# A change to a kernel

A Trainium2 kernel in raw Bass. Each change is traced through the code before it is run; then its result is given, and at the end why.

## The inputs

From the reference program:

~~~python
kernel_name = 'mk_metaformer_d1_conv_nchw256_r4_8d0fac'
~~~

The reference program's inputs, by name, type and shape:

~~~text
x: float32 [4, 64, 16, 16]
L0_conv_w_off: float32 [27, 64, 3, 3]
L0_conv_b_off: float32 [27]
L0_conv_w_dcn: float32 [64, 64, 3, 3]
L0_ffn_Wg: float32 [64, 8]
L0_ffn_bg: float32 [8]
L0_ffn_W1: float32 [8, 64, 256]
L0_ffn_b1: float32 [8, 256]
L0_ffn_W2: float32 [8, 256, 64]
L0_ffn_b2: float32 [8, 64]
~~~

## The kernel

This version passes the check below. Parts that the changes do not touch are left out, as marked.

~~~python
from contextlib import ExitStack
import concourse.bass as bass
from concourse import mybir
F32 = mybir.dt.float32
F32R = mybir.dt.float32r
I32 = mybir.dt.int32
U32 = mybir.dt.uint32
ACT = mybir.ActivationFunctionType
ALU = mybir.AluOpType
P = 128
NB, C, H, W = 4, 64, 16, 16
HW = H * W
NT = HW // P
KS = 3
TAPS = KS * KS
OM = 3 * TAPS
O = 64
E, HID = 8, 256
HC = HID // P
PAIRS = E // 2
ST = HW // P
RPT = P // W
HP, WP = H + 2, W + 2
GROUP = 3
UNITS = TAPS // GROUP
# ... lines 26 to 37 stand in the diff
             t1=(43, 47, 47, 51), stack=(54, 54, 54, 58), gate=(58, 59, 58, 62), logits=(60, 66, 60, 64),
             weights=(70, 71, 70, 76), spread0=(74, 74, 74, 81), spread1=(77, 78, 81, 83), xn=(-31, -33, -34, -33),
             fold=(110, 110, 114, 97))
ACT_AT = dict(hi=0, hats=(-11, -20, -20, -20), conv=(-26, -30, -30, -31), value=(-17, -23, -17, -19),
              half=(37, 39, 40, 40), stack=(54, 54, 54, 58), gate=(58, 56, 56, 61), tanh=(64, 66, 64, 70),
              weights=(69, 70, 70, 75), spread0=(73, 74, 74, 79), spread1=(77, 79, 78, 83), pad=(-42, -34, -35, -34))
DVE_AT = dict(lo=4, positions=(-18, -24, -24, -24), value=(-13, -19, -14, -15),
              product=(0, 0, 0, -12, -13, -14, -12, -13, -14, -12, -13, -14, -6, -7, -8, -6, -7, -8, -12, -13, -14,
                  -7, -14, -15, -13, -8, -9, -9, -3, -10, -7, -8, -9, -7, -8, -13), residual=(41, 41, 40, 41),
              stats=(46, 44, 44, 48), norm=(48, 51, 51, 55), top=(60, 64, 64, 68), gates=(64, 66, 66, 70),
# ... lines 48 to 61 stand in the diff
    return [b for b in range(first, NB) if BEATS * b + offsets[b] == beat]
def setup_due(beat, name):
    return [i for i in range(len(V_PIECES)) if SETUP_AT.get(f"{name}{i}") == beat]
def taps_due(beat, offset):
    slot, rest = divmod(beat - offset, TAP_BEATS)
    return [slot] if rest == 0 and 0 <= slot < SLOTS else []
def pieces_due(beat, offset):
    offsets = (offset,) * NB if isinstance(offset, int) else offset
    return [(b, piece) for b in range(1, NB) for piece in range(len(V_PIECES))
            if BEATS * b + offsets[b] + VALUE_STEP * piece == beat]
# ... lines 72 to 74 left out
def products_due(beat, offset):
    offsets = (offset,) * SLOTS if isinstance(offset, int) else offset
    return [slot for slot in range(GROUP, SLOTS) if TAP_BEATS * slot + offsets[slot] == beat]
def on_pool(u, j):
    return j in POOL_TILES[u]
def made(slot, pool):
    if slot < GROUP:
        return slot + 1
    if pool:
# ... lines 84 to 94 stand in the diff
    with ctx:
        def sb(name, shape, dt=F32):
            return ctx.enter_context(nc.sbuf_tensor(name, shape, dt))
        def ps(name):
            return ctx.enter_context(nc.psum_tensor(name, [P, 512], F32))
        def sem(name):
            return ctx.enter_context(nc.semaphore(name))
        xt = sb("xt", [P, NB * NT, C])
# ... lines 103 to 112 stand in the diff
        b2_col = sb("b2_col", [P, PAIRS])
        w2_sb = sb("w2_sb", [P, E, HC, O])
# ... lines 115 to 123 stand in the diff
        sel = sb("sel", [2 * E, PAIRS, 2 * O], F32R)
        grid = sb("grid", [P, W])
        eight = sb("eight", [P, E])
# ... lines 127 to 133 left out
        base = sb("base", [P, NT, OM])
# ... lines 135 to 139 left out
        xn1_hl = sb("xn1_hl", [P, NB * NT, 2 * C], F32R)
# ... lines 141 to 151 left out
        at = sb("at", [P, AT_RING, NT, GROUP, HW])
        a_hi = sb("a_hi", [P, A_RING, ST, HW], F32R)
        a_lo = sb("a_lo", [P, A_RING, ST, HW], F32R)
        v_hl = sb("v_hl", [P, NB, ST, TAPS, 2 * O], F32R)
        c1 = sb("c1", [O, 2, HW])
        c2 = sb("c2", [O, 2, HW])
        t1 = sb("t1", [O, NB, HW])
        st2 = sb("st2", [P, NT, 6])
# ... lines 160 to 170 stand in the diff
        topf = sb("topf", [P, NT, 2])
        diff = sb("diff", [P, NT])
        tanh_d = sb("tanh_d", [P, NT])
        pw = sb("pw", [P, NT, 2])
        onehot = sb("onehot", [P, NT, 2, E])
        gated = sb("gated", [P, NT, 2, E])
        wd = sb("wd", [P, NT, E])
# ... lines 178 to 184 stand in the diff
        bank_t = [ps("bank_t0"), ps("bank_t1")]
        bank_o = ps("bank_o")
        bank_p = ps("bank_p")
# ... lines 188 to 206 stand in the diff
        om_done, om_saved, omT, pos_ready, tanh_done, dist_ready, hats_ready, haty_ready = (
            sem(n) for n in ("om_done", "om_saved", "omT", "pos_ready", "tanh_done", "dist_ready", "hats_ready", "haty_ready"))
        v_done, v_hi, v_lo = sem("v_done"), sem("v_hi"), sem("v_lo")
        at_dve, at_pool = sem("at_dve"), sem("at_pool")
        tap_T, tap_hi, tap_lo, tap_mm = sem("tap_T"), sem("tap_hi"), sem("tap_lo"), sem("tap_mm")
        lo_half, t1_ready, t1T, var2, rstd2, xn2_ready, xn2T, x2s_ready = (
            sem(n) for n in ("lo_half", "t1_ready", "t1T", "var2", "rstd2", "xn2_ready", "xn2T", "x2s_ready"))
        lg_done, lg_saved, lgT, logit_ready, diff_ready, tanh_d_done, wd_ready, wdT, wt_ready, spread_done, spread_ready = (
            sem(n) for n in ("lg_done", "lg_saved", "lgT", "logit_ready", "diff_ready", "tanh_d_done", "wd_ready", "wdT", "wt_ready",
                             "spread_done", "spread_ready"))
        h_done, h_ready, y_done, tmp_ready, ya_ready, fold_done, fin_ready, stored = (
            sem(n) for n in ("h_done", "h_ready", "y_done", "tmp_ready", "ya_ready", "fold_done", "fin_ready", "stored"))
# ... lines 219 to 221 left out
        def _(sp):
            sp.dma_start(xt[:, 0:NT, :], x_tok[:, 0:NT, :]).then_inc(ld_xt0, 16)
            sp.dma_start(xt[:, NT:, :], x_tok[:, NT:, :]).then_inc(ld_xt1, 16)
# ... lines 225 to 244 stand in the diff
            sp.wait_ge(stored, 16 * NB)
        @block.gpsimd
        def _(pool):
            pool.memset(ident[:, :], 0.0).then_inc(pool_const, 1)
            pool.wait_ge(pool_const, 1)
            pool.affine_select(out=ident[:, :], in_=ident[:, :], compare_op=ALU.not_equal, fill=1.0, base=0,
                               pattern=[[-1, P]], channel_multiplier=1).then_inc(pool_const, 1)
            pool.memset(power[:, :], -0.5).then_inc(pool_const, 1)
            pool.iota(pidx[:, :], pattern=[[0, 1]], base=0, channel_multiplier=1).then_inc(pool_const, 1)
            pool.iota(grid[:, :], pattern=[[1, W]], base=0, channel_multiplier=0,
                      allow_small_or_imprecise_dtypes=True).then_inc(pool_const, 1)
            pool.iota(tapyx[:, 0:TAPS], pattern=[[1, KS], [0, KS]], base=-1, channel_multiplier=0,
                      allow_small_or_imprecise_dtypes=True).then_inc(pool_const, 1)
            pool.iota(tapyx[:, TAPS:], pattern=[[0, KS], [1, KS]], base=-1, channel_multiplier=0,
                      allow_small_or_imprecise_dtypes=True).then_inc(pool_const, 1)
            pool.memset(xpad[:, :, :, :].bitcast(F32), 0.0).then_inc(pool_const, 1)
            def rstd(var, src, dst, n, ready):
                pool.wait_ge(var, n)
                pool.wait_ge(pool_const, 3)
                pool.tensor_tensor(dst, src, power[:, 0:src.shape[1]], ALU.pow).then_inc(ready, 1)
            rstd(var1, ve1[:, 0:NT], rs1[:, 0:NT], 1, rstd1)
            pool.memset(sel_f[:, :, :, :], 0.0).then_inc(pool_chain, 1)
# ... lines 267 to 273 stand in the diff
            def product(u, taps=(0, GROUP)):
                b, g = divmod(u, UNITS)
                if b == 0:
# ... lines 277 to 281 left out
                if u >= AT_RING:
                    pool.wait_ge(tap_T, GROUP * (u - AT_RING + 1))
                k0, k1 = (g * GROUP + k for k in taps)
                shape = [P, k1 - k0, H, W]
                for j in range(NT):
                    if on_pool(u, j):
                        last = pool.tensor_tensor(
                            at[:, u % AT_RING, j, taps[0]:taps[1], :].rearrange("p k (y x) -> p k y x", x=W),
                            haty[:, b % 2, j, k0:k1, :].unsqueeze(3).broadcast_to(shape),
                            hats[:, b % 2, j, TAPS + k0:TAPS + k1, :].unsqueeze(2).broadcast_to(shape), ALU.mult)
                        last.then_inc(at_pool, 1)
            pool.wait_ge(pos_ready, 1)
            pool.tensor_tensor(dist[:, 1, :, :], pos[:, 0, 1, 0:2 * TAPS].unsqueeze(2).broadcast_to([P, 2 * TAPS, W]),
                               grid[:, :].unsqueeze(1).broadcast_to([P, 2 * TAPS, W]), ALU.subtract).then_inc(dist_ready, 1)
            pool.wait_ge(mask_ready, 1)
            pool.wait_ge(hats_ready, 1)
            pool.tensor_tensor(haty[:, 0, 1, :, :], hats[:, 0, 1, 0:TAPS, :],
                               mask[:, 0, 1, :].unsqueeze(2).broadcast_to([P, TAPS, H]), ALU.mult).then_inc(hats0_ready[1], 1)
            for k in range(GROUP):
                product(0, (k, k + 1))
            pool.iota(eight[:, :], pattern=[[1, E]], base=0, channel_multiplier=0,
                      allow_small_or_imprecise_dtypes=True).then_inc(eight_ready, 1)
            def distances(b):
                pool.wait_ge(pos_ready, b + 1)
                pool.wait_ge(hats_ready, b)
                pool.tensor_tensor(dist[:, :, :, :],
                                   pos[:, b % 2, :, 0:2 * TAPS].unsqueeze(3).broadcast_to([P, NT, 2 * TAPS, W]),
                                   grid[:, :].unsqueeze(1).unsqueeze(1).broadcast_to([P, NT, 2 * TAPS, W]),
                                   ALU.subtract).then_inc(dist_ready, 1)
            def masked_hats(b):
                pool.wait_ge(tanh_done, b + 1)
                pool.tensor_scalar(mask[:, b % 2, :, :], tanh_m[:, b % 2, :, :], 0.5, 0.5, ALU.mult, ALU.add).then_inc(mask_ready, 1)
                pool.wait_ge(mask_ready, b + 1)
                pool.wait_ge(hats_ready, b + 1)
                pool.tensor_tensor(haty[:, b % 2, :, :, :], hats[:, b % 2, :, 0:TAPS, :],
                                   mask[:, b % 2, :, :].unsqueeze(3).broadcast_to([P, NT, TAPS, H]), ALU.mult).then_inc(haty_ready, 1)
            for beat in range(LAST_BEAT + 1):
                for b in due(beat, POOL_AT["haty"], 1):
                    masked_hats(b)
                for b in due(beat, POOL_AT["dist"], 1):
# ... lines 322 to 332 stand in the diff
                    if 0 < j < PAIRS - (b == NB - 1):
                        pool.wait_ge(tmp_ready, PAIRS * b + j + 1)
                        if j > 1:
                            pool.wait_ge(ya_ready, (PAIRS - 1) * b + j - 1)
# ... lines 337 to 339 left out
                        pool.tensor_tensor(ya[:, j - 1, :], prev, tmp[:, j, :], ALU.add).then_inc(ya_ready, 1)
        @block.scalar
        def _(act):
            for half in range(2):
                act.dma_start(woff_raw[half * C:(half + 1) * C, :, :], w_off).then_inc(ld_woff, 16)
            act.wait_ge(pool_const, 3)
            act.activation(tanh_d[:, 0:1], power[:, 0:1], ACT.Gelu).then_inc(act_chain, 1)
            chain = [1]
            def chained(ins):
                chain[0] += 1
                ins.then_inc(act_chain, 1)
                act.wait_ge(act_chain, chain[0])
            def pad_image(b, bank, col):
                act.wait_ge(xn1T, b + 1)
                act.wait_ge(pool_const, CONSTS)
                act.activation(xpad[:, b, 1:1 + H, 1:1 + W],
                               bank[:, col:col + HW].rearrange("p (y x) -> p y x", x=W), ACT.Copy).then_inc(xpad_ready, 1)
                act.activation(xflat[:, b, :], bank[:, col:col + HW], ACT.Copy).then_inc(xflat_ready, 1)
            def save_offsets(b):
                act.wait_ge(om_done, b + 1)
                bank = bank_h[0] if b == 0 else bank_p
                act.activation(om_sb[:, b % 2, :], bank[0:2 * OM, 0:HW], ACT.Copy).then_inc(om_saved, 1)
            def hat_steps(b):
# ... lines 363 to 365 left out
                first = NT - 1 if b == 0 else 0
                chained(act.activation(adist[:, first:, :, :], dist[:, first:, :, :], ACT.Abs))
                act.activation(hats[:, b % 2, first:, :, :], adist[:, first:, :, :], ACT.Relu, bias=1.0, scale=-1.0).then_inc(hats_ready, 1)
            def value_hi(b, piece):
                st, k0, n = V_PIECES[piece]
                bank = V0_BANKS[piece] if b == 0 else bank_p
                act.wait_ge(v_done, len(V_PIECES) * b + piece + 1)
                act.activation(v_hl[:, b, st, k0:k0 + n, 0:O], bank[:, 0:n * O].rearrange("p (k o) -> p k o", o=O),
                               ACT.Copy).then_inc(v_hi, 1)
            act.wait_ge(ld_wdcn, 32)
            act.activation(wdcn_hi[:, :, :], wdcn_raw[:, :, :], ACT.Copy).then_inc(wdcn_hi_ready, 1)
            pad_image(0, bank_p, 0)
# ... lines 378 to 381 left out
            for beat in range(LAST_BEAT + 1):
                for slot in taps_due(beat, ACT_AT["hi"]):
                    act.wait_ge(tap_T, slot + 1)
                    if slot >= A_RING:
                        act.wait_ge(tap_mm, slot - A_RING + 1)
                    act.activation(a_hi[:, slot % A_RING, :, :].rearrange("p s t -> p (s t)"), t_bank(slot)[:, :],
# ... lines 388 to 397 stand in the diff
                for b in due(beat, ACT_AT["hats"], 1):
                    hat_steps(b)
                for b in due(beat, ACT_AT["tanh"]):
                    act.wait_ge(diff_ready, b + 1)
                    act.activation(tanh_d[:, :], diff[:, :], ACT.Tanh, scale=0.5).then_inc(tanh_d_done, 1)
                for b in due(beat, ACT_AT["half"]):
# ... lines 404 to 406 left out
                    act.activation(c1[:, b % 2, :], bank_o[O:2 * O, 0:HW], ACT.Copy).then_inc(lo_half, 1)
                for b in due(beat, ACT_AT["conv"], 1):
                    save_offsets(b)
                for b, piece in pieces_due(beat, ACT_AT["value"]):
                    value_hi(b, piece)
# ... lines 412 to 422 stand in the diff
                for half in range(2):
                    for b in due(beat, ACT_AT[f"spread{half}"]):
                        if b == NB - 1:
                            continue
                        act.wait_ge(spread_done, 2 * b + half + 1)
                        if b >= 2:
# ... lines 429 to 444 stand in the diff
            def chained(ins):
                chain[0] += 1
                ins.then_inc(dve_chain, 1)
                dve.wait_ge(dve_chain, chain[0])
            def norm_stats(tiles, ready):
                for t in tiles:
                    last = dve.bn_stats(st1[:, t, :], xt[:, t, :])
                chained(last)
                for t in tiles:
                    last = dve.bn_aggr(mv1[:, t, :], st1[:, t, :])
                chained(last)
                a, z = tiles[0], tiles[-1] + 1
                dve.tensor_scalar(ve1[:, a:z], mv1[:, a:z, 1], LN_C_EPS, None, ALU.add).then_inc(ready, 1)
            def norm_apply(tiles, n):
                dve.wait_ge(rstd1, n)
                for t in tiles:
                    last = dve.tensor_scalar(xn1[:, t, :], xt[:, t, :], mv1[:, t, 0:1], rs1[:, t:t + 1], ALU.subtract, ALU.mult)
                chained(last)
            def norm_split(tiles):
                a, z = tiles[0], tiles[-1] + 1
                chained(dve.tensor_copy(xn1_hl[:, a:z, 0:C], xn1[:, a:z, :]))
                dve.tensor_tensor(xn1_hl[:, a:z, C:], xn1[:, a:z, :], xn1_hl[:, a:z, 0:C].bitcast(F32),
                                  ALU.subtract).then_inc(xn1_ready, 1)
            def make_base():
                dve.wait_ge(pool_const, 7)
                dve.tensor_scalar(prow_i[:, :], pidx[:, :], W.bit_length() - 1, None, ALU.arith_shift_right)
                chained(dve.tensor_scalar(pcol_i[:, :], pidx[:, :], W - 1, None, ALU.bitwise_and))
                dve.tensor_copy(prow[:, :], prow_i[:, :])
                chained(dve.tensor_copy(pcol[:, :], pcol_i[:, :]))
                chained(dve.tensor_scalar(tapyx[:, 0:TAPS], tapyx[:, 0:TAPS], prow[:, 0:1], None, ALU.add))
# ... lines 475 to 480 left out
            def add_bias():
                dve.wait_ge(ld_boff, 16)
                dve.tensor_tensor(base[:, :, :], base[:, :, :], boff_bc[:, :].unsqueeze(1).broadcast_to([P, NT, OM]),
                                  ALU.add).then_inc(base_ready, 1)
            def positions(b):
# ... lines 486 to 488 left out
                dve.tensor_tensor(pos[:, b % 2, :, :], bank_p[:, 0:NT * 2 * OM].rearrange("p (j m) -> p j m", j=NT)[:, :, OM:],
                                  pos_a[:, :, :], ALU.add).then_inc(pos_ready, 1)
            def hats_0():
# ... lines 492 to 497 left out
                dve.tensor_scalar(mask[:, 0, :, :], tanh_m[:, 0, :, :], 0.5, 0.5, ALU.mult, ALU.add).then_inc(mask_ready, 1)
                dve.wait_ge(mask_ready, 1)
                dve.tensor_tensor(haty[:, 0, 0, :, :], hats[:, 0, 0, 0:TAPS, :],
                                  mask[:, 0, 0, :].unsqueeze(2).broadcast_to([P, TAPS, H]), ALU.mult).then_inc(hats0_ready[0], 1)
            def product(slot):
# ... lines 503 to 510 left out
                if u >= AT_RING:
                    dve.wait_ge(tap_T, GROUP * (u - AT_RING + 1))
                for j in range(NT):
                    if not on_pool(u, j):
                        dve.tensor_tensor(
                            at[:, u % AT_RING, j, slot % GROUP, :].rearrange("p (y x) -> p y x", x=W),
                            haty[:, b % 2, j, k, :].unsqueeze(2).broadcast_to([P, H, W]),
                            hats[:, b % 2, j, TAPS + k, :].unsqueeze(1).broadcast_to([P, H, W]), ALU.mult).then_inc(at_dve, 1)
            def value_lo(b, piece):
                st, k0, n = V_PIECES[piece]
                bank = V0_BANKS[piece] if b == 0 else bank_p
                dve.wait_ge(v_hi, len(V_PIECES) * b + piece + 1)
                dve.tensor_tensor(v_hl[:, b, st, k0:k0 + n, O:], bank[:, 0:n * O].rearrange("p (k o) -> p k o", o=O),
                                  v_hl[:, b, st, k0:k0 + n, 0:O].bitcast(F32), ALU.subtract).then_inc(v_lo, 1)
            def split(hi, lo, raw, ready):
                chained(dve.tensor_copy(hi, raw))
                dve.tensor_tensor(lo, raw, hi.bitcast(F32), ALU.subtract).then_inc(ready, 1)
            first, rest = list(range(NT)), list(range(NT, NB * NT))
            make_base()
            dve.wait_ge(ld_xt0, 16)
            norm_stats(first, var1)
            add_bias()
            norm_apply(first, 1)
            norm_split(first)
            dve.wait_ge(ld_woff, 32)
# ... lines 536 to 543 stand in the diff
            positions(0)
            dve.wait_ge(pos_ready, 1)
            hats_0()
            for slot in range(GROUP):
                product(slot)
            def finish(b):
                dve.wait_ge(fold_done, b + 1)
                dve.tensor_tensor(fin[:, b, :], bank_c[0:O, 0:HW], t1[:, b, :], ALU.add).then_inc(fin_ready, 1)
            for beat in range(LAST_BEAT + 1):
# ... lines 553 to 560 left out
                    product(slot)
                for slot in taps_due(beat, DVE_AT["lo"]):
                    dve.wait_ge(tap_hi, slot + 1)
# ... lines 564 to 574 stand in the diff
                    if b == 0:
                        dve.wait_ge(ld_xc, 16)
                    dve.wait_ge(lo_half, b + 1)
                    chained(dve.tensor_tensor(c2[:, b % 2, :], c1[:, b % 2, :], xc[:, b, :], ALU.add))
                    dve.tensor_tensor(t1[:, b, :], bank_o[0:O, 0:HW], c2[:, b % 2, :], ALU.add).then_inc(t1_ready, 1)
                for b in due(beat, DVE_AT["stats"]):
                    dve.wait_ge(t1T, b + 1)
                    for j in range(NT):
                        last = dve.bn_stats(st2[:, j, :], bank_c[:, j * O:(j + 1) * O])
                    chained(last)
                    for j in range(NT):
                        last = dve.bn_aggr(mv2[:, b % 2, j, :], st2[:, j, :])
                    chained(last)
# ... lines 588 to 608 stand in the diff
                    chained(last)
                    dve.tensor_tensor(diff[:, :], top[:, :, 0], top[:, :, 1], ALU.subtract).then_inc(diff_ready, 1)
                    for j in range(NT):
                        last = dve.max_index(topi[:, j, :], top[:, j, :], logit[:, j, :])
                    chained(last)
                    chained(dve.tensor_copy(topf[:, :, :], topi[:, :, 0:2]))
                    if b == 0:
                        dve.wait_ge(eight_ready, 1)
                    dve.tensor_tensor(onehot[:, :, :, :], eight[:, :].unsqueeze(1).unsqueeze(1).broadcast_to([P, NT, 2, E]),
                                      topf[:, :, :].unsqueeze(3).broadcast_to([P, NT, 2, E]), ALU.is_equal)
                for b in due(beat, DVE_AT["gates"]):
                    dve.wait_ge(tanh_d_done, b + 1)
                    dve.tensor_scalar(pw[:, :, 0], tanh_d[:, :], 0.5, 0.5, ALU.mult, ALU.add)
                    chained(dve.tensor_scalar(pw[:, :, 1], tanh_d[:, :], -0.5, 0.5, ALU.mult, ALU.add))
                    chained(dve.tensor_tensor(gated[:, :, :, :], onehot[:, :, :, :],
                                              pw[:, :, :].unsqueeze(3).broadcast_to([P, NT, 2, E]), ALU.mult))
                    chained(dve.tensor_tensor(wd[:, :, :], gated[:, :, 0, :], gated[:, :, 1, :], ALU.add))
                    split(wd_hl[:, :, 0:E], wd_hl[:, :, E:], wd[:, :, :], wd_ready)
                for half in range(2):
                    for b in due(beat, DVE_AT[f"spread{half}"], NB - 1):
                        dve.wait_ge(spread_done, 2 * b + half + 1)
                        dve.tensor_copy(spread[:, b % 2, 2 * half:2 * half + 2, :].rearrange("p j t -> p (j t)"),
                                        bank_c[:, :]).then_inc(spread_ready, 1)
                for b, j in second_products(beat):
                    dve.wait_ge(y_done, PAIRS * b + j + 1)
                    dve.wait_ge(spread_ready, 2 * b + j // 2 + 1)
                    if b > 0:
                        dve.wait_ge(ya_ready, (PAIRS - 1) * (b - 1) + max(j, 1))
                    dve.scalar_tensor_tensor(tmp[:, j, :], Y_BANKS[b][j][:, 0:HW], b2_col[:, j:j + 1], spread[:, b % 2, j, :],
                                             ALU.add, ALU.mult).then_inc(tmp_ready, 1)
# ... lines 639 to 643 left out
        def _(pe):
            released = {}
            def take(name, sem_, value):
                if name in released:
                    pe.wait_ge(*released[name])
                released[name] = (sem_, value)
# ... lines 650 to 654 left out
            def conv(b):
                bank = bank_h[0] if b == 0 else bank_p
# ... lines 657 to 670 left out
            def value(b, piece):
                st, k0, n = V_PIECES[piece]
                count = len(V_PIECES) * b + piece + 1
                if b == 0:
                    bank = V0_BANKS[piece]
                    released[("c", "y", "o", "h1")[piece]] = (v_lo, count)
                else:
                    bank = bank_p
                    take("p", v_lo, count)
                pe.wait_ge(wdcn_ready, 1)
                pe.wait_ge(xflat_ready, b + 1)
                src = xflat[:, b, st * P:(st + 1) * P]
                pe.matmul(bank[:, 0:n * O], src, wdcn_hi[:, k0:k0 + n, :], start=True, stop=False)
                pe.matmul(bank[:, 0:n * O], src, wdcn_lo[:, k0:k0 + n, :], start=False, stop=True).then_inc(v_done, 1)
            def keep_warm(n, bank):
                for _ in range(n):
                    pe.matmul(bank[:, 0:P], ident[:, :], ident[:, :], start=True, stop=True)
            pe.wait_ge(pool_const, 2)
            keep_warm(WARM, bank_y)
            released["p"] = (xflat_ready, 1)
            transpose_xn(0, bank_p, 0)
            pe.wait_ge(woff_ready, 1)
# ... lines 693 to 697 left out
            keep_warm(WARM_TAPS, bank_t[1])
            def sample(slot):
                b, k = divmod(slot, TAPS)
                pe.wait_ge(tap_lo, slot + 1)
# ... lines 702 to 705 left out
                for st in range(ST):
                    for part in (a_hi, a_lo):
                        last = pe.matmul(bank_o[:, 0:HW], v_hl[:, b, st, k, :], part[:, slot % A_RING, st, :],
# ... lines 709 to 744 stand in the diff
                pe.wait_ge(fold_ready, 1)
                last_b = b == NB - 1
                pe.wait_ge(ya_ready, (PAIRS - 1) * (b + 1) - last_b)
                last = pe.matmul(bank_c[0:O, 0:HW], fold[:, :], ya[:, PAIRS - 2 - last_b, :], start=True, stop=not last_b)
                if last_b:
                    pe.wait_ge(tmp_ready, PAIRS * NB)
                    last = pe.matmul(bank_c[0:O, 0:HW], fold[:, :], tmp[:, PAIRS - 1, :], start=False, stop=True)
                last.then_inc(fold_done, 1)
            for beat in range(LAST_BEAT + 1):
                for slot in taps_due(beat, PE_AT["tap"]):
                    pe.wait_ge(at_dve, made(slot, False))
                    pe.wait_ge(at_pool, made(slot, True))
                    last_tap = max((t for t in range(slot) if t_bank(t) is t_bank(slot)), default=None)
                    if last_tap is not None:
                        pe.wait_ge(tap_lo, last_tap + 1)
                    if slot == 3:
                        pe.wait_ge(v_lo, len(V_PIECES))
                    for st in range(ST):
                        for j in range(NT):
                            last = pe.transpose(t_bank(slot)[:, st * HW + j * P:st * HW + (j + 1) * P],
                                                at[:, slot // GROUP % AT_RING, j, slot % GROUP, st * P:(st + 1) * P], ident[:, :])
# ... lines 766 to 768 left out
                for b in due(beat, PE_AT["xn"], 1):
                    take("p", xflat_ready, b + 1)
                    transpose_xn(b, bank_p, 0)
# ... lines 772 to 778 left out
                for b in due(beat, PE_AT["t1"]):
                    take("c", xn2_ready, b + 1)
                    pe.wait_ge(t1_ready, b + 1)
                    for j in range(NT):
                        last = pe.transpose(bank_c[:, j * O:(j + 1) * O], t1[:, b, j * P:(j + 1) * P], ident[0:O, 0:O])
                    last.then_inc(t1T, 1)
                for b in due(beat, PE_AT["stack"]):
# ... lines 786 to 803 stand in the diff
                    pe.wait_ge(wd_ready, b + 1)
                    for j in range(NT):
                        last = pe.transpose(bank_c[0:2 * E, j * P:(j + 1) * P], wd_hl[:, j, :].bitcast(F32), ident[:, :])
                    last.then_inc(wdT, 1)
                for half in range(2):
                    for b in due(beat, PE_AT[f"spread{half}"]):
                        take("c", spread_ready, 2 * b + half + 1)
                        pe.wait_ge(wt_ready, b + 1)
                        pe.wait_ge(sel_ready, 1)
# ... lines 813 to 823 stand in the diff
            experts_out(PAIRS * NB - 1)
            fold_experts(NB - 1)
def kernel(**inputs):
    import numpy as np
    import concourse.bacc as bacc
    from concourse.bass_utils import run_bass_kernel_spmd
    x = np.asarray(inputs["x"])
    w_off = np.asarray(inputs["L0_conv_w_off"])
    b_off = np.asarray(inputs["L0_conv_b_off"])
    order = np.concatenate([np.arange(TAPS) * 2, np.arange(TAPS) * 2 + 1, np.arange(2 * TAPS, 3 * TAPS)])
    arrays = {
        "x_tok": x.reshape(NB, C, NT, P).transpose(3, 0, 2, 1).reshape(P, NB * NT, C),
        "x_ch": x.reshape(NB, C, HW).transpose(1, 0, 2),
        "w_off": w_off[order].reshape(OM, C, TAPS).transpose(1, 2, 0),
        "b_off": b_off[order],
# ... lines 839 to 848 stand in the diff
    args = [nc.dram_tensor(n, a.shape, mybir.dt.from_np(a.dtype), kind="ExternalInput").ap() for n, a in arrays.items()]
    out = nc.dram_tensor("out_0", (NB, C, HW), F32, kind="ExternalOutput").ap()
    metaformer_kernel(nc, *args, out)
    r = run_bass_kernel_spmd(nc, [arrays], core_ids=[0])
    return r.results[0]["out_0"].reshape(NB, C, H, W)
~~~

## The check

Each version is built for the chip and then run in the instruction-level simulator with its race detector on. The run must end, and the outputs must be finite and agree with the reference within bounds. A version can fail by a data race, a semaphore race, a deadlock, NaN or inf, wrong values, a read of memory that it has not written, or a refusal by the build. The simulator fills memory that was never written with NaN and refuses most reads of bytes that still belong to an earlier tile.

## Change 1, to the kernel above

~~~diff
--- before.py
+++ after.py
@@ -26,12 +26,12 @@
 SLOTS = NB * TAPS
 TAP_BEATS = 4
 BEATS = TAP_BEATS * TAPS
-W1_CHUNKS = 2
 V_PIECES = [(st, lo, n) for st in range(ST) for lo, n in ((0, 5), (5, 4))]
 LN_C_EPS, LN_T_EPS = 1e-6, 1e-5
-AT_RING, A_RING, H_RING = 4, 6, 4
+AT_RING, A_RING, H_RING = 4, 6, 3
 T_WIDE = 12
 LAG = 1
+HALF = E // 2
 WARM = 10
 WARM_TAPS = 8
 PE_AT = dict(tap=0, sample=8, conv=(-27, -32, -31, -32), om=(-23, -28, -27, -28), value=(-15, -21, -17, -17),
@@ -48,14 +48,13 @@
               xn=(-34, -36, -39, -36), fin=(111, 111, 111, 98), spread0=(75, 75, 75, 79), spread1=(79, 79, 79, 83))
 POOL_AT = dict(dist=(-19, -28, -28, -28), haty=(-12, -19, -19, -15), product=(3, 5, 3, 3, 3, 3, 3, 3, 3, 3, 3, -1),
                rstd=(42, 41, 40, 45))
-SETUP_AT = dict(w1_hi0=11, w1_hi1=29, w1_lo0=40, w1_lo1=41, sel=31, v0_0=3, v0_1=6, v0_2=1, v0_3=1)
+SETUP_AT = dict(sel=31, v0_0=3, v0_1=6, v0_2=1, v0_3=1)
 VALUE_STEP = 6
-FFN_AT = [[67, 74, 77, 83, 88, 93, 97, 105],
-          [69, 74, 77, 83, 88, 98, 100, 104],
-          [71, 74, 85, 89, 91, 92, 97, 106],
-          [74, 77, 80, 81, 82, 86, 89, 89]]
+FFN_AT = [[71, 80, 91, 101],
+          [72, 80, 93, 102],
+          [73, 87, 92, 100],
+          [76, 81, 84, 89]]
 POOL_TILES = [(1,), (0, 1), (1,), (0, 1), (0, 1), (1,), (0, 1), (0, 1), (0, 1), (0, 1), (0, 1), (0, 1)]
-W1_POOL = [True, False]
 LAST_BEAT = BEATS * (NB - 1) + FFN_AT[-1][-1]
 def due(beat, offset, first=0):
     offsets = (offset,) * NB if isinstance(offset, int) else offset
@@ -84,11 +83,11 @@
         return GROUP + sum(on_pool(u, j) for u in range(1, slot // GROUP + 1) for j in range(NT))
     return GROUP + sum(not on_pool(t // GROUP, j) for t in range(GROUP, slot + 1) for j in range(NT))
 def first_products(beat):
-    return [(b, e) for b in range(NB) for e in range(E) if BEATS * b + FFN_AT[b][e] == beat]
+    return [(b, j) for b in range(NB) for j in range(PAIRS) if BEATS * b + FFN_AT[b][j] == beat]
 def second_products(beat):
     def through(s):
-        first = sum(BEATS * b + FFN_AT[b][e] <= s for b in range(NB) for e in range(E))
-        return (first if s == LAST_BEAT else max(0, first - LAG)) // 2
+        first = sum(BEATS * b + FFN_AT[b][j] <= s for b in range(NB) for j in range(PAIRS))
+        return first if s == LAST_BEAT else max(0, first - LAG)
     return [divmod(n, PAIRS) for n in range(through(beat - 1), through(beat))]
 def metaformer_kernel(nc, x_tok, x_ch, w_off, b_off, w_dcn, wg, bg, w1, b1, w2, b2, out):
     ctx = ExitStack()
@@ -103,10 +102,8 @@
         xc = sb("xc", [C, NB, HW])
         woff_raw = sb("woff_raw", [P, TAPS, OM])
         wdcn_raw = sb("wdcn_raw", [P, TAPS, O])
-        w1_raw = sb("w1_raw", [P, E // 2, HID])
-        w1_half_hi = sb("w1_half_hi", [P, E // 2, HID], F32R)
-        w1_half_lo = sb("w1_half_lo", [P, E // 2, HID], F32R)
-        wg_raw = sb("wg_raw", [P, E])
+        w1_sb = sb("w1_sb", [P, HALF, HID])
+        wg_sb = sb("wg_sb", [C, E])
         boff_bc = sb("boff_bc", [P, OM])
         bg_bc = sb("bg_bc", [P, E])
         b1_col = sb("b1_col", [P, E * HC])
@@ -115,9 +112,6 @@
         woff = sb("woff", [P, TAPS, 2 * OM], F32R)
         wdcn_hi = sb("wdcn_hi", [P, TAPS, O], F32R)
         wdcn_lo = sb("wdcn_lo", [P, TAPS, O], F32R)
-        w1_hi = sb("w1_hi", [P, E, HID], F32R)
-        w1_lo = sb("w1_lo", [P, E, HID], F32R)
-        wg_hl = sb("wg_hl", [P, 2 * E], F32R)
         ident = sb("ident", [P, P])
         fold = sb("fold", [P, O])
         sel_f = sb("sel_f", [2 * E, PAIRS, 2, O])
@@ -160,11 +154,9 @@
         mv2 = sb("mv2", [P, 2, NT, 2])
         ve2 = sb("ve2", [P, 2, NT])
         rs2 = sb("rs2", [P, 2, NT])
-        xn2 = sb("xn2", [P, NT, C])
-        xn2_hl = sb("xn2_hl", [P, NT, 2 * C], F32R)
-        x2s = sb("x2s", [P, 2, HW], F32R)
-        lg_sb = sb("lg_sb", [2 * E, HW])
-        lg_a = sb("lg_a", [P, NT, E])
+        xn2 = sb("xn2", [P, NT, 2, C])
+        x2s = sb("x2s", [P, 2, HW])
+        lg_sb = sb("lg_sb", [E, HW])
         logit = sb("logit", [P, NT, E])
         top = sb("top", [P, NT, 8])
         topi = sb("topi", [P, NT, 8], U32)
@@ -178,7 +170,7 @@
         wd_hl = sb("wd_hl", [P, NT, 2 * E], F32R)
         wt = sb("wt", [2 * E, HW], F32R)
         spread = sb("spread", [P, 2, PAIRS, HW])
-        hid = sb("hid", [P, H_RING, HC, HW])
+        hid = sb("hid", [P, H_RING, 2, HC, HW])
         tmp = sb("tmp", [P, PAIRS, HW])
         ya = sb("ya", [P, 3, HW])
         fin = sb("fin", [O, NB, HW])
@@ -188,19 +180,19 @@
         bank_c = ps("bank_c")
         bank_h = [ps("bank_h0"), ps("bank_h1")]
         bank_y = ps("bank_y")
-        Y_BANKS = [[bank_y] * PAIRS] * (NB - 2) + [[bank_y, bank_p] * 2, [bank_y, bank_p, *bank_t]]
-        def h_bank(n):
-            return bank_h[n % 2] if n < E * (NB - 1) else [*bank_h, bank_o][n % 3]
+        Y_BANKS = [[bank_y] * PAIRS] * (NB - 2) + [[bank_y, bank_p] * 2] * 2
+        def h_banks(n):
+            return bank_t if n >= PAIRS * (NB - 2) and n % 2 else bank_h
         def t_bank(slot):
             return (bank_t + bank_h)[slot % 4] if slot < T_WIDE else bank_t[slot % 2]
         V0_BANKS = [bank_c, bank_y, bank_o, bank_h[1]]
         ld_xt0, ld_xt1, ld_xc, ld_woff, ld_wdcn = (sem(n) for n in ("ld_xt0", "ld_xt1", "ld_xc", "ld_woff", "ld_wdcn"))
         ld_w1, ld_w2, ld_wg, ld_boff, ld_bias = (sem(n) for n in ("ld_w1", "ld_w2", "ld_wg", "ld_boff", "ld_bias"))
         pool_const = sem("pool_const")
-        base_ready, woff_ready, wdcn_ready, wg_ready, w1_lo_ready, w1_copied, fold_ready, sel_ready, eight_ready = (
-            sem(n) for n in ("base_ready", "woff_ready", "wdcn_ready", "wg_ready", "w1_lo_ready", "w1_copied", "fold_ready", "sel_ready", "eight_ready"))
+        base_ready, woff_ready, wdcn_ready, fold_ready, sel_ready, eight_ready = (
+            sem(n) for n in ("base_ready", "woff_ready", "wdcn_ready", "fold_ready", "sel_ready", "eight_ready"))
         hats0_ready = [sem("hats0_ready0"), sem("hats0_ready1")]
-        wdcn_hi_ready, w1_hi_ready, mask_ready = sem("wdcn_hi_ready"), sem("w1_hi_ready"), sem("mask_ready")
+        wdcn_hi_ready, mask_ready = sem("wdcn_hi_ready"), sem("mask_ready")
         dve_chain, act_chain, pool_chain = sem("dve_chain"), sem("act_chain"), sem("pool_chain")
         var1, rstd1, xn1_ready, xn1T, xpad_ready, xflat_ready = (
             sem(n) for n in ("var1", "rstd1", "xn1_ready", "xn1T", "xpad_ready", "xflat_ready"))
@@ -225,20 +217,13 @@
             sp.dma_start(boff_bc[:, :], b_off.partition_broadcast(P)).then_inc(ld_boff, 16)
             for half in range(2):
                 sp.dma_start(wdcn_raw[half * C:(half + 1) * C, :, :], w_dcn).then_inc(ld_wdcn, 16)
-            for half in range(2):
-                sp.dma_start(wg_raw[half * C:(half + 1) * C, :], wg).then_inc(ld_wg, 16)
-            sp.dma_start(w1_raw[:, :, :], w1).then_inc(ld_w1, 16)
+            sp.dma_start(wg_sb[:, :], wg).then_inc(ld_wg, 16)
+            sp.dma_start(w1_sb[:, :, :], w1).then_inc(ld_w1, 16)
             sp.dma_start(xc[:, :, :], x_ch).then_inc(ld_xc, 16)
             sp.dma_start(bg_bc[:, :], bg.partition_broadcast(P)).then_inc(ld_bias, 16)
             sp.dma_start(b1_col[:, :], b1).then_inc(ld_bias, 16)
             sp.dma_start(b2_col[:, :], b2).then_inc(ld_bias, 16)
             sp.dma_start(w2_sb[:, :, :, :], w2).then_inc(ld_w2, 16)
-            for dst, part, ready in ((w1_hi, w1_half_hi, w1_hi_ready), (w1_lo, w1_half_lo, w1_lo_ready)):
-                sp.wait_ge(ready, W1_CHUNKS)
-                for half in range(2):
-                    for rows in range(2):
-                        sp.dma_start(dst[rows * C:(rows + 1) * C, half * E // 2:(half + 1) * E // 2, :].bitcast(F32),
-                                     part[half * C:(half + 1) * C, :, :].bitcast(F32)).then_inc(w1_copied, 16)
             for b in range(NB):
                 sp.wait_ge(fin_ready, b + 1)
                 sp.dma_start(out[b], fin[:, b, :]).then_inc(stored, 16)
@@ -267,7 +252,7 @@
             for i, row in enumerate((0, -E)):
                 pool.wait_ge(pool_chain, i + 1)
                 pool.affine_select(out=sel_f[:, :, :, :], in_=sel_f[:, :, :, :], compare_op=ALU.not_equal, fill=1.0,
-                                   base=row, pattern=[[-2, PAIRS], [-1, 2], [0, O]], channel_multiplier=1).then_inc(pool_chain, 1)
+                                   base=row, pattern=[[-1, PAIRS], [-HALF, 2], [0, O]], channel_multiplier=1).then_inc(pool_chain, 1)
             pool.wait_ge(wdcn_hi_ready, 1)
             pool.tensor_tensor(wdcn_lo[:, :, :], wdcn_raw[:, :, :], wdcn_hi[:, :, :].bitcast(F32), ALU.subtract).then_inc(wdcn_ready, 1)
             rstd(var1, ve1[:, NT:], rs1[:, NT:], 2, rstd1)
@@ -322,11 +307,6 @@
                     distances(b)
                 for u in units_due(beat, POOL_AT["product"]):
                     product(u)
-                for i in setup_due(beat, "w1_lo"):
-                    if W1_POOL[i]:
-                        pool.wait_ge(w1_hi_ready, i + 1)
-                        es = slice(i * E // 2 // W1_CHUNKS, (i + 1) * E // 2 // W1_CHUNKS)
-                        pool.tensor_tensor(w1_half_lo[:, es, :], w1_raw[:, es, :], w1_half_hi[:, es, :].bitcast(F32), ALU.subtract).then_inc(w1_lo_ready, 1)
                 for b in due(beat, POOL_AT["rstd"]):
                     rstd(var2, ve2[:, b % 2, :], rs2[:, b % 2, :], b + 1, rstd2)
                 for b, j in second_products(beat):
@@ -388,10 +368,6 @@
                                    ACT.Copy).then_inc(tap_hi, 1)
                 for b in due(beat, ACT_AT["pad"], 1):
                     pad_image(b, bank_p, 0)
-                for i in setup_due(beat, "w1_hi"):
-                    act.wait_ge(ld_w1, 16)
-                    es = slice(i * E // 2 // W1_CHUNKS, (i + 1) * E // 2 // W1_CHUNKS)
-                    act.activation(w1_half_hi[:, es, :], w1_raw[:, es, :], ACT.Copy).then_inc(w1_hi_ready, 1)
                 if beat == SETUP_AT["sel"]:
                     act.wait_ge(pool_chain, 3)
                     act.activation(sel[:, :, :], sel_f[:, :, :, :].rearrange("r j e o -> r j (e o)"), ACT.Copy).then_inc(sel_ready, 1)
@@ -412,11 +388,11 @@
                 for b in due(beat, ACT_AT["stack"]):
                     act.wait_ge(xn2T, b + 1)
                     if b >= 2:
-                        act.wait_ge(h_done, E * (b - 1))
+                        act.wait_ge(h_done, PAIRS * (b - 1))
                     act.activation(x2s[:, b % 2, :], bank_c[:, 0:HW], ACT.Copy).then_inc(x2s_ready, 1)
                 for b in due(beat, ACT_AT["gate"]):
                     act.wait_ge(lg_done, b + 1)
-                    act.activation(lg_sb[:, :], bank_c[0:2 * E, 0:HW], ACT.Copy).then_inc(lg_saved, 1)
+                    act.activation(lg_sb[:, :], bank_c[0:E, 0:HW], ACT.Copy).then_inc(lg_saved, 1)
                 for b in due(beat, ACT_AT["weights"]):
                     act.wait_ge(wdT, b + 1)
                     act.activation(wt[:, :], bank_c[0:2 * E, 0:HW], ACT.Copy).then_inc(wt_ready, 1)
@@ -429,16 +405,18 @@
                             act.wait_ge(tmp_ready, PAIRS * (b - 1))
                         act.activation(spread[:, b % 2, 2 * half:2 * half + 2, :].rearrange("p j t -> p (j t)"),
                                        bank_c[:, :], ACT.Copy).then_inc(spread_ready, 1)
-                for b, e in first_products(beat):
-                    n = E * b + e
+                for b, j in first_products(beat):
+                    n = PAIRS * b + j
                     act.wait_ge(h_done, n + 1)
                     if n == 0:
                         act.wait_ge(ld_bias, 48)
                     if n >= H_RING:
-                        act.wait_ge(y_done, (n - H_RING) // 2 + 1)
-                    for c in range(HC):
-                        act.activation(hid[:, n % H_RING, c, :], h_bank(n)[:, c * HW:(c + 1) * HW], ACT.Gelu,
-                                       bias=b1_col[:, e * HC + c:e * HC + c + 1]).then_inc(h_ready, 1)
+                        act.wait_ge(y_done, n - H_RING + 1)
+                    for half in range(2):
+                        for c in range(HC):
+                            col = (j + HALF * half) * HC + c
+                            act.activation(hid[:, n % H_RING, half, c, :], h_banks(n)[half][:, c * HW:(c + 1) * HW], ACT.Gelu,
+                                           bias=b1_col[:, col:col + 1]).then_inc(h_ready, 1)
         @block.vector
         def _(dve):
             chain = [0]
@@ -536,8 +514,6 @@
             split(woff[:, :, 0:OM], woff[:, :, OM:], woff_raw[:, :, :], woff_ready)
             dve.wait_ge(ld_xt1, 16)
             norm_stats(rest, var1)
-            dve.wait_ge(ld_wg, 32)
-            split(wg_hl[:, 0:E], wg_hl[:, E:], wg_raw[:, :], wg_ready)
             dve.tensor_copy(fold[0:O, :], ident[0:O, 0:O])
             dve.tensor_copy(fold[O:, :], ident[O:, O:]).then_inc(fold_ready, 1)
             dve.wait_ge(base_ready, 1)
@@ -564,11 +540,6 @@
                     dve.tensor_tensor(a_lo[:, slot % A_RING, :, :].rearrange("p s t -> p (s t)"), t_bank(slot)[:, :],
                                       a_hi[:, slot % A_RING, :, :].bitcast(F32).rearrange("p s t -> p (s t)"),
                                       ALU.subtract).then_inc(tap_lo, 1)
-                for i in setup_due(beat, "w1_lo"):
-                    if not W1_POOL[i]:
-                        dve.wait_ge(w1_hi_ready, i + 1)
-                        es = slice(i * E // 2 // W1_CHUNKS, (i + 1) * E // 2 // W1_CHUNKS)
-                        dve.tensor_tensor(w1_half_lo[:, es, :], w1_raw[:, es, :], w1_half_hi[:, es, :].bitcast(F32), ALU.subtract).then_inc(w1_lo_ready, 1)
                 for piece in setup_due(beat, "v0_"):
                     value_lo(0, piece)
                 for b in due(beat, DVE_AT["residual"]):
@@ -588,21 +559,18 @@
                     dve.tensor_scalar(ve2[:, b % 2, :], mv2[:, b % 2, :, 1], LN_T_EPS, None, ALU.add).then_inc(var2, 1)
                 for b in due(beat, DVE_AT["norm"]):
                     dve.wait_ge(rstd2, b + 1)
-                    for j in range(NT):
-                        last = dve.tensor_scalar(xn2[:, j, :], bank_c[:, j * O:(j + 1) * O], mv2[:, b % 2, j, 0:1],
-                                                 rs2[:, b % 2, j:j + 1], ALU.subtract, ALU.mult)
-                    chained(last)
                     if b > 0:
                         dve.wait_ge(xn2T, b)
-                    split(xn2_hl[:, :, 0:C], xn2_hl[:, :, C:], xn2[:, :, :], xn2_ready)
+                    for j in range(NT):
+                        last = dve.tensor_scalar(xn2[:, j, :, :], bank_c[:, j * O:(j + 1) * O].unsqueeze(1).broadcast_to([P, 2, C]),
+                                                 mv2[:, b % 2, j, 0:1], rs2[:, b % 2, j:j + 1], ALU.subtract, ALU.mult)
+                    last.then_inc(xn2_ready, 1)
                 for b in due(beat, DVE_AT["top"]):
                     dve.wait_ge(lgT, b + 1)
                     if b == 0:
                         dve.wait_ge(ld_bias, 48)
-                    lg = bank_c[:, 0:NT * 2 * E].rearrange("p (j m) -> p j m", j=NT)
-                    chained(dve.tensor_tensor(lg_a[:, :, :], lg[:, :, 0:E],
-                                              bg_bc[:, :].unsqueeze(1).broadcast_to([P, NT, E]), ALU.add))
-                    dve.tensor_tensor(logit[:, :, :], lg[:, :, E:], lg_a[:, :, :], ALU.add).then_inc(logit_ready, 1)
+                    dve.tensor_tensor(logit[:, :, :], bank_c[:, 0:NT * E].rearrange("p (j m) -> p j m", j=NT),
+                                      bg_bc[:, :].unsqueeze(1).broadcast_to([P, NT, E]), ALU.add).then_inc(logit_ready, 1)
                     dve.wait_ge(logit_ready, b + 1)
                     for j in range(NT):
                         last = dve.max(top[:, j, :], logit[:, j, :])
@@ -709,36 +677,35 @@
                                          start=(k == 0 and st == 0 and part is a_hi),
                                          stop=(k == TAPS - 1 and st == ST - 1 and part is a_lo))
                 last.then_inc(tap_mm, 1)
-            def hidden(b, e):
-                n = E * b + e
+            def hidden(b, j):
+                n = PAIRS * b + j
                 if n == 0:
                     pe.wait_ge(tap_lo, T_WIDE)
-                    pe.wait_ge(w1_copied, 16 * 8)
-                if e == 0:
+                    pe.wait_ge(ld_w1, 16)
+                if j == 0:
                     pe.wait_ge(x2s_ready, b + 1)
-                last_expert = max((m for m in range(n) if h_bank(m) is h_bank(n)), default=None)
-                if last_expert is not None:
-                    pe.wait_ge(h_ready, HC * (last_expert + 1))
+                if h_banks(n) is bank_t:
+                    pe.wait_ge(tap_lo, SLOTS)
+                last_pair = max((m for m in range(n) if h_banks(m) is h_banks(n)), default=None)
+                if last_pair is not None:
+                    pe.wait_ge(h_ready, 2 * HC * (last_pair + 1))
                 for c in range(HC):
-                    dst = h_bank(n)[:, c * HW:(c + 1) * HW]
-                    pe.matmul(dst, w1_hi[:, e, c * P:(c + 1) * P], x2s[:, b % 2, :], start=True, stop=False)
-                    last = pe.matmul(dst, w1_lo[:, e, c * P:(c + 1) * P], x2s[:, b % 2, :], start=False, stop=True)
+                    for half in range(2):
+                        rows = slice(half * C, (half + 1) * C)
+                        last = pe.matmul(h_banks(n)[half][:, c * HW:(c + 1) * HW], w1_sb[rows, j, c * P:(c + 1) * P],
+                                         x2s[rows, b % 2, :], start=True, stop=True)
                 last.then_inc(h_done, 1)
             def experts_out(n):
                 b, j = divmod(n, PAIRS)
                 if n == 0:
                     pe.wait_ge(ld_w2, 16)
                 bank = Y_BANKS[b][j]
-                if bank is bank_y or bank is bank_p:
-                    take("y" if bank is bank_y else "p", tmp_ready, PAIRS * b + j + 1)
-                else:
-                    pe.wait_ge(tap_lo, SLOTS)
+                take("y" if bank is bank_y else "p", tmp_ready, n + 1)
                 pe.wait_ge(h_ready, HC * 2 * (n + 1))
                 for c in range(HC):
                     for half in range(2):
-                        e = 2 * j + half
-                        last = pe.matmul(bank[O * half:O * half + O, 0:HW], w2_sb[:, e, c, :], hid[:, (E * b + e) % H_RING, c, :],
-                                         start=(c == 0), stop=(c == HC - 1))
+                        last = pe.matmul(bank[O * half:O * half + O, 0:HW], w2_sb[:, j + HALF * half, c, :],
+                                         hid[:, n % H_RING, half, c, :], start=(c == 0), stop=(c == HC - 1))
                 last.then_inc(y_done, 1)
             def fold_experts(b):
                 take("c", fin_ready, b + 1)
@@ -786,18 +753,18 @@
                     take("c", x2s_ready, b + 1)
                     pe.wait_ge(xn2_ready, b + 1)
                     for j in range(NT):
-                        last = pe.transpose(bank_c[:, j * P:(j + 1) * P], xn2_hl[:, j, :].bitcast(F32), ident[:, :])
+                        last = pe.transpose(bank_c[:, j * P:(j + 1) * P], xn2[:, j, :, :].rearrange("p h c -> p (h c)"), ident[:, :])
                     last.then_inc(xn2T, 1)
                 for b in due(beat, PE_AT["gate"]):
                     take("c", lg_saved, b + 1)
-                    pe.wait_ge(wg_ready, 1)
+                    pe.wait_ge(ld_wg, 16)
                     pe.wait_ge(x2s_ready, b + 1)
-                    pe.matmul(bank_c[0:2 * E, 0:HW], wg_hl[:, :], x2s[:, b % 2, :], start=True, stop=True).then_inc(lg_done, 1)
+                    pe.matmul(bank_c[0:E, 0:HW], wg_sb[:, :], x2s[0:C, b % 2, :], start=True, stop=True).then_inc(lg_done, 1)
                 for b in due(beat, PE_AT["logits"]):
                     pe.wait_ge(lg_saved, b + 1)
                     take("c", logit_ready, b + 1)
                     for j in range(NT):
-                        last = pe.transpose(bank_c[:, j * 2 * E:(j + 1) * 2 * E], lg_sb[:, j * P:(j + 1) * P], ident[0:2 * E, 0:2 * E])
+                        last = pe.transpose(bank_c[:, j * E:(j + 1) * E], lg_sb[:, j * P:(j + 1) * P], ident[0:E, 0:E])
                     last.then_inc(lgT, 1)
                 for b in due(beat, PE_AT["weights"]):
                     take("c", wt_ready, b + 1)
@@ -813,11 +780,10 @@
                         for j in range(2):
                             last = pe.matmul(bank_c[:, j * HW:(j + 1) * HW], sel[:, 2 * half + j, :], wt[:, :], start=True, stop=True)
                         last.then_inc(spread_done, 1)
-                for b, e in first_products(beat):
-                    hidden(b, e)
-                    issued = E * b + e + 1
-                    if issued > LAG and (issued - LAG) % 2 == 0:
-                        experts_out((issued - LAG) // 2 - 1)
+                for b, j in first_products(beat):
+                    hidden(b, j)
+                    if PAIRS * b + j >= LAG:
+                        experts_out(PAIRS * b + j - LAG)
                 for b in due(beat, PE_AT["fold"]):
                     if b < NB - 1:
                         fold_experts(b)
@@ -839,10 +805,10 @@
         "w_dcn": np.asarray(inputs["L0_conv_w_dcn"]).reshape(O, C, TAPS).transpose(1, 2, 0),
         "wg": np.asarray(inputs["L0_ffn_Wg"]),
         "bg": np.asarray(inputs["L0_ffn_bg"]),
-        "w1": np.asarray(inputs["L0_ffn_W1"]).reshape(2, E // 2, C, HID).transpose(0, 2, 1, 3).reshape(P, E // 2, HID),
+        "w1": np.asarray(inputs["L0_ffn_W1"]).reshape(2, HALF, C, HID).transpose(0, 2, 1, 3).reshape(P, HALF, HID),
         "b1": np.asarray(inputs["L0_ffn_b1"]).reshape(E * HC, P).T,
         "w2": np.asarray(inputs["L0_ffn_W2"]).reshape(E, HC, P, O).transpose(2, 0, 1, 3),
-        "b2": np.asarray(inputs["L0_ffn_b2"]).reshape(PAIRS, 2 * O).T,
+        "b2": np.asarray(inputs["L0_ffn_b2"]).reshape(2, HALF, O).transpose(0, 2, 1).reshape(2 * O, HALF),
     }
     arrays = {f"in_{n}": np.ascontiguousarray(a) for n, a in arrays.items()}
     nc = bacc.Bacc("TRN2", target_bir_lowering=False, num_devices=1)
~~~

### Trace

1. The hunks, in the diff's order.
   - Constants: `W1_CHUNKS` goes, `H_RING` 4 to 3, `HALF` = 4 is new.
   - Schedule: `SETUP_AT` loses the w1 entries. `FFN_AT` has four beats per batch instead of eight. `W1_POOL` goes.
   - `first_products`/`second_products` count pairs, no longer experts.
   - Buffers: `w1_sb`, `wg_sb` replace the raw and split weights. `xn2` is [P, NT, 2, C]; `x2s` is F32; `lg_sb` is [E, HW]; `hid` is [P, 3, 2, HC, HW].
   - Banks: `Y_BANKS`, `h_banks`. Semaphores for the w1 and wg splits go.
   - Sync engine: fewer loads, no w1 copies. Pool: new `sel_f` pattern, w1 split gone.
   - Scalar: w1 split gone; new counts for stack, gate and Gelu.
   - Vector: wg and w1 splits gone; norm writes twice; top adds only the bias.
   - Tensor: `hidden`, `experts_out`, stack, gate, logits, product loop.
   - Host: w1 and b2 layouts.

2. Do the pair layouts agree? Pair j holds experts j and j+4. w1 reshaped (2, HALF, C, HID) puts expert 4·half+j at rows half·64 onward, index j. The bias column is `(j + HALF * half) * HC + c`, and w2 uses `j + HALF * half`. b2 becomes row half·64+o, column j. The selector is one where r − j − 4·half equals 0 or 8, matching the hi and lo rows of `wd_hl`. All agree.

3. Who writes `x2s` rows 64 to 127? The norm broadcasts `bank_c` over two halves into `xn2`, whose transpose gives 128 rows with both halves alike. `dve.wait_ge(xn2T, b)` now precedes the overwrite, and `last.then_inc(xn2_ready, 1)` follows both tiles on a FIFO engine. For b=2 the stack copy waits `h_done` ≥ 4, the end of batch 0's four pairs. This closes.

4. Are the row-tiled matmuls legal? Half 0 uses rows 0:64 and half 1 rows 64:128 of both operands, all F32. They write `h_banks(n)[0]` and `[1]`. The Trainium skill's PSUM page states that two row tiles must not write one bank and quadrant at the same time; here the banks differ. Column halves c are single-matmul groups, so clearing bits loses no partial sum. The gate matmul has K=64, M=8, and its load is covered by `pe.wait_ge(ld_wg, 16)`; w1 is covered by `pe.wait_ge(ld_w1, 16)`. Nothing is left waiting on a removed semaphore in the printed lines.

5. Are the hidden banks reused safely? Pairs n<8 all use `bank_h`; n=1 waits `h_ready` ≥ 4, the four Gelus of pair 0. Pair 9 is the first on `bank_t` and waits `tap_lo` ≥ 36, so all taps are drained. Pair 10 waits `h_ready` ≥ 36 for pair 8. The ring: Gelu n=3 waits `y_done` ≥ 1, which `experts_out(0)` gives after `hidden(1)`. Every slot is released by its reader.

6. Space: the split copies of w1 are removed, far more than the 4 KiB by which `hid` grows. No sum is needed.

7. The schedule decides program order on each engine, so beats must agree with the waits. BEATS = 36. New first products fall at:
   - batch 0: 71, 80, 91, 101
   - batch 1: 108, 116, 129, 138
   - batch 2: 145, 159, 164, 172
   - batch 3: 184, 189, 192, 197

   With LAG = 1, pair m is evacuated at the beat of first product m+1. Pair 0 goes at 80, pair 3 at 108, pair 7 at 145, pair 11 at 184.

8. Does each fold follow its last evacuation? The Tensor fold beats are 110, 36+110 = 146 and 72+114 = 186 for batches 0 to 2. Pairs 3, 7 and 11 are evacuated at 108, 145 and 184, each earlier. The first spread of batch 1 on Tensor is also at 110, before fold in the loop body; fold takes `bank_c` after `spread_ready` 3, which Scalar gives at 110. This closes.

9. Does each `finish` on Vector come after the evacuation that its fold needs? `fin=(111, 111, 111, 98)` is unchanged. Batch 0: 111, against pair 3 at 108. Batch 1: 147, against pair 7 at 145. Batch 2: 72+111 = 183, against pair 11 at 184. Here the order is reversed.

10. Check of the 184. At s = 183 `first` counts 4+4+4 = 12, so `max(0, first - LAG)` = 11: pairs 0 to 10. At s = 184 batch 3's first product (108+76) makes 13, so pair 11, that is (b=2, j=3), comes out at beat 184. In the passing version the counts were experts: pair 11 needed `first` = 25, reached at 108+74 = 182, one beat before 183. The old order was therefore sound.

11. Follow the waits. At beat 183 Vector runs `finish(2)`: `dve.wait_ge(fold_done, b + 1)`, value 3. The third `fold_done` comes from `fold_experts(2)`, issued by Tensor at beat 186 after `pe.wait_ge(ya_ready, (PAIRS - 1) * (b + 1) - last_b)`, value 9. The ninth `ya_ready` is Pool's add for (2, 3), which first does `pool.wait_ge(tmp_ready, PAIRS * b + j + 1)`, value 12. The twelfth `tmp_ready` is on Vector's `scalar_tensor_tensor` for (2, 3), at beat 184, queued behind the wait at 183. Vector waits for Tensor, Tensor for Pool, Pool for Vector.

12. Can another increment break the cycle? `fold_done` is raised only by `fold_experts`, once per batch, so it stands at 2. `ya_ready` is raised once per add: 3+3+2 = 8 before the missing add. `tmp_ready` stands at 11. The line that calls `finish` in the beat loop is left out; the printed table gives it beat 183, and placing it before or after the second products within that beat changes nothing.

13. Remaining places. `bank_p` in batches 2 and 3 is guarded by `take`. `experts_out` keeps the two halves in different quadrants, so their accumulation groups are independent. The top step reads one PSUM input only. These close.

14. Ranking: no race, illegal operand or wrong layout was found before beat 183. The cycle of step 11 does not depend on timing, because every edge is program order or a semaphore with one source. The forecast is that the kernel hangs after the eleventh pair's evacuation, with batch 2's fold never issued. The remaining doubt is the unprinted call of `finish`.

Verdict before the run: it deadlocks (chance of passing: 5 in 100).

### Result

The version deadlocked.

~~~text
DeadlockException: Deadlock detected!
simulate(): machine quiescent with 10 timeline(s) still parked — deadlock:
  Core 0: DVE waits for PE, PE waits for PL, PL waits for DVE.
  Core 0: DVE is stuck at I-1031 (TensorTensor, kernel.py:527): fold_done (Sem171) is 2 and must be >= 3. PE I-1931 (Matmult, kernel.py:715) would add 1, but PE is stuck at it; 1 more instruction would add to it.
  Core 0: PE is stuck at I-1931 (Matmult, kernel.py:715): ya_ready (Sem170) is 8 and must be >= 9. PL I-211 (TensorTensor, kernel.py:320) would add 1, but comes 1 instruction after I-210, where PL is stuck; 2 more instructions would add to it.
  Core 0: PL is stuck at I-210 (EventSemaphore, just before kernel.py:320): tmp_ready (Sem169) is 11 and must be >= 12. DVE I-1035 (TensorScalarPtr, kernel.py:605) would add 1, but comes 2 instructions after I-1031, where DVE is stuck; 4 more instructions would add to it.
  Core 0: SP is stuck at I-69 (DMACopy, kernel.py:229): fin_ready (Sem172) is 2 and must be >= 3. DVE I-1031 (TensorTensor, kernel.py:527) would add 1, but DVE is stuck at it; 1 more instruction would add to it.
  Core 0: ACT is stuck at I-545 (EventSemaphore, just before kernel.py:418): h_done (Sem166) is 13 and must be >= 14. PE I-1942 (Matmult, kernel.py:695) would add 1, but comes 8 instructions after I-1931, where PE is stuck; 2 more instructions would add to it.
~~~

## Trying a fix

Steps 9 to 11 found this fault: the message's `fold_done` 2 of 3, `ya_ready` 8 of 9 and `tmp_ready` 11 of 12 are that cycle. The unchanged third entry of `fin`, 111, can be raised to put `finish(2)` after beat 184, yet before Vector's `spread0` at 187.

~~~diff
--- before.py
+++ after.py
@@ -46,5 +46,5 @@
                   -7, -14, -15, -13, -8, -9, -9, -3, -10, -7, -8, -9, -7, -8, -13), residual=(41, 41, 40, 41),
               stats=(46, 44, 44, 48), norm=(48, 51, 51, 55), top=(60, 64, 64, 68), gates=(64, 66, 66, 70),
-              xn=(-34, -36, -39, -36), fin=(111, 111, 111, 98), spread0=(75, 75, 75, 79), spread1=(79, 79, 79, 83))
+              xn=(-34, -36, -39, -36), fin=(111, 111, 113, 98), spread0=(75, 75, 75, 79), spread1=(79, 79, 79, 83))
 POOL_AT = dict(dist=(-19, -28, -28, -28), haty=(-12, -19, -19, -15), product=(3, 5, 3, 3, 3, 3, 3, 3, 3, 3, 3, -1),
                rstd=(42, 41, 40, 45))
~~~

`finish(2)` moves to beat 185, behind the twelfth `tmp_ready` at 184 wherever the unprinted call stands. It stays before Vector's `spread0` at 187, whose `spread_done` needs `take("c", ...)` to see `fin_ready` 3. Batches 0 and 1 already finish at 111 and 147, after 108 and 145. Batch 3's tail closes on paper. The main risk is a race or wrong value in the tail, which the deadlock hid. Chance of passing: 88 in 100.

The patched version passed the check.

The run confirms that moving `finish(2)` to beat 185 removes the deadlock, and that no race or wrong value lay hidden in the tail; the patched version was not run on a chip. The patch cures the fault. It adds no wait and undoes no line of the change, and gives up only the earlier place of `finish(2)` in Vector's queue. The printed beats of batches 0 and 1 show no second place to mend. That batch 3's tail closes rests in part on left-out lines of Vector: beat 206, which `fin` gives `finish(3)`, lies past `LAST_BEAT`, 197, so its call is not reached in the beat loop and is not printed.

## Why change 1 failed

The deciding rule comes from the code: each engine runs its instructions in program order, so a wait must not stand ahead of an instruction of the same engine that it needs through other engines. Before the change pair 11 stood at beat 182, ahead of `finish(2)`, and that placing alone protected it.

On a chip the same waits could never be met: the Trainium skill's page on debugging hangs names an unsatisfiable set of semaphore waits as a cause.

The trace in hindsight. The forecast of the trace was right, and steps 9 to 11 decided it. The recount gives the same beats and semaphore values. Step 12 and the last step left open the unprinted call of `finish`; the message settles that Vector meets that wait before the product it depends on.

To carry over. When a change alters the beats or the counting unit of a hand-written schedule, recompute for each batch the beat of every wait and of the same engine's instruction that the wait depends on through other engines, and check that the latter is queued first.
